# A change to a kernel

A Trainium2 kernel in raw Bass. Each change is traced through the code before it is run; then its result is given, and at the end why.

## The inputs

From the reference program:

~~~python
kernel_name = 'mk_recurrent_d2_jaxref_r8_0e0e1d'
~~~

The reference program's inputs, by name, type and shape:

~~~text
L0_attn_x: float32 [4, 1024, 128]
L0_attn_Wk: float32 [128, 128]
L0_attn_Wq: float32 [128, 128]
L0_attn_Wv: float32 [128, 128]
L0_attn_Wa: float32 [128, 128]
L0_attn_Wb: float32 [128, 128]
L0_ffn_w1_w: float32 [512, 128]
L0_ffn_w1_s: float32 [512]
L0_ffn_w2_w: float32 [512, 128]
L0_ffn_w2_s: float32 [512]
L0_ffn_h1_w: float32 [512, 512]
L0_ffn_h1_s: float32 [512]
L0_ffn_h2_w: float32 [512, 512]
L0_ffn_h2_s: float32 [512]
L0_ffn_w3_w: float32 [128, 512]
L0_ffn_w3_s: float32 [128]
L1_attn_Wq: float32 [128, 512]
L1_attn_bq: float32 [512]
L1_attn_Wk: float32 [128, 512]
L1_attn_bk: float32 [512]
L1_attn_Wv: float32 [128, 512]
L1_attn_bv: float32 [512]
L1_attn_Wo: float32 [512, 128]
L1_attn_bo: float32 [128]
L1_attn_alpha: float32 [8, 64]
L1_attn_aug_param: float32 [1, 8, 64]
L1_attn_ln_scale: float32 [128]
L1_attn_ln_bias: float32 [128]
L1_ffn_W_qkv: float32 [128, 384]
L1_ffn_b_qkv: float32 [384]
L1_ffn_W_gate: float32 [128, 8]
L1_ffn_b_gate: float32 [8]
L1_ffn_W_experts: float32 [8, 128, 128]
L1_ffn_b_experts: float32 [8, 128]
~~~

## The kernel

This version passes the check below. Parts that the changes do not touch are left out, as marked.

~~~python
from contextlib import ExitStack
import concourse.bass as bass
from concourse import mybir
ALU = mybir.AluOpType
ACT = mybir.ActivationFunctionType
F32 = mybir.dt.float32
F32R = mybir.dt.float32r
I32 = mybir.dt.int32
AX = mybir.AxisListType
P = 128
B, S, D = 4, 1024, 128
NT = S // P
CH = 512
NCH = S // CH
TPC = CH // P
HID = 512
KM = HID // P
H1, HD1 = 8, 64
HM, HDM = 16, 8
GH = 4
NG = HM // GH
E = 8
# ... lines 23 to 42 left out
HEAD_ROWS = (slice(64, 80), slice(96, 112))
# ... lines 44 to 53 left out
def side_piece(b, k_):
    what, i = SIDE.get(k_, ("", 0))
    return ("", 0) if what in ("xT", "r") and b == B - 1 else (what, i)
# ... lines 57 to 68 left out
CI, CO, CHD, CBM, CSEL, CMASK = 0, 128, 256, 288, 304, 816
NCST = 816 + NT * E
FW1, FW2, FH1, FH2, FW3 = 0, HID, 2 * HID, 2 * HID + KM * HID, 2 * HID + 2 * KM * HID
NFW = FW3 + KM * D
FW_PART = 2 * NFW // 3
FW_HALVES = (slice(0, FW_PART), slice(FW_PART, NFW))
LQ, LK, LV, LM, LG, LE = 0, HID, 2 * HID, 3 * HID, 3 * HID + 3 * D, 3 * HID + 3 * D + E
NLW = LE + E * D
class Signal:
    def __init__(self, ctx, nc, name, per, start=0, left_out=0):
        self.sem, self.per, self.name, self.given = ctx.enter_context(nc.semaphore(name)), per, name, 0
        self.start, self.left_out = start, left_out
    def at(self, b, k):
        return b * self.per + k + self.start
    def check(self):
        assert self.given == self.per * B - self.left_out, (self.name, self.given, self.per)
def build_program(nc, x, fw, lw, aw, wo, cst, cols, rows, bexp, out):
    with ExitStack() as ctx:
        def sb(name, shape, dt=F32):
            return ctx.enter_context(nc.sbuf_tensor(name, shape, dt))
        def sem(name):
            return ctx.enter_context(nc.semaphore(name))
        def sig(name, per=1, start=0, left_out=0):
            return Signal(ctx, nc, name, per, start, left_out)
        fw_sb = sb("fw_sb", [P, NFW], F32R)
        wblk = sb("wblk", [P, 2, HID])
        lw_hi, lw_lo = sb("lw_hi", [P, NLW], F32R), sb("lw_lo", [P, NLW], F32R)
        gh_hi, gh_lo = sb("gh_hi", [P, 2 * D], F32R), sb("gh_lo", [P, 2 * D], F32R)
        wo_sb = sb("wo_sb", [P, KM * D])
# ... lines 98 to 103 left out
        rows_sb = sb("rows_sb", [P, 4 * D + E])
# ... lines 105 to 107 left out
        flags = sb("flags", [P, 8])
        iflag = sb("iflag", [P, 2], I32)
        ident, ones = cst_sb[:, CI:CI + P], cst_sb[:, CO:CO + P]
        xres = sb("xres", [P, NT, D])
# ... lines 112 to 117 left out
        wk = sb("wk", [P, 4 * S])
# ... lines 119 to 123 left out
        bias_q = sb("bias_q", [P, NG])
# ... lines 125 to 128 left out
        mean, var, rstd, half, mean1, var1, rstd1, shift1 = (st[:, NT * i:NT * (i + 1)] for i in range(10, 18))
        xnv = xn[:, :].rearrange("p (t d) -> p t d", d=D)
# ... lines 131 to 134 left out
        s_nat = wk[:, 0:S]
        act32 = [wk[:, S + i * CH:S + (i + 1) * CH] for i in range(3)]
        uaug = wk[:, S + 3 * CH:S + 3 * CH + NT * (D + 1)].rearrange("p (t n) -> p t n", n=D + 1)
        negrow, shift = spl[0:1, 2, :], spl[:, 2, :]
        vaug4 = vaug[:, 0:NT * HM * (HDM + 1)].rearrange("p (t h n) -> p t h n", t=NT, n=HDM + 1)
        prods = [wk[:, (2 + u) * CH % (4 * S):(2 + u) * CH % (4 * S) + CH] for u in range(NCH * KM)]
        qz = sb("qz", [P, KM, S])
        v1 = [wk[:, 2 * S + i * CH:2 * S + (i + 1) * CH] for i in range(4)]
        g2, fin, xn0 = (qz[:, i, :].rearrange("p (t d) -> p t d", d=D) for i in (0, 1, 3))
        att, moe = (big[:, 1, i, :].rearrange("p (t d) -> p t d", d=D) for i in (2, 3))
        moe2 = wk[:, S:2 * S].rearrange("p (t d) -> p t d", d=D)
        oT = [wk[:, i * CH:(i + 1) * CH] for i in range(2)]
        late = cst_sb[:, CSEL:CSEL + 4 * P]
        attn, glog, rec = late[:, 0:NT * QUAD], late[:, NT * QUAD:NT * QUAD + NT * E], late[:, NT * QUAD + NT * E:NT * QUAD + NT * E + TPC * GH]
        q_st, k_st = hid[:, 0].rearrange("p a k n -> p (a k n)").rearrange("p (g n) -> p g n", g=NG), \
            hid[:, 1].rearrange("p a k n -> p (a k n)").rearrange("p (g n) -> p g n", g=NG)
# ... lines 151 to 154 left out
        in_quad = cst_sb[:, CBM:CBM + HM].rearrange("p (g r) -> p g r", r=GH)[:, :, GH - 1].unsqueeze(1).broadcast_to([P, NG, GH])
        ps = ctx.enter_context(nc.psum_tensor("ps", [P, 8, CH], F32))
        wblk_in = [sig("wblk_in%d" % i, 8 * len(W_BLOCKS)) for i in range(2)]
        wblk_used = sig("wblk_used", len(W_BLOCKS), 1)
        small_in, aw_in, lw_in, wo_in, fw_in = sem("small_in"), sem("aw_in"), sem("lw_in"), sem("wo_in"), [sem("fw_in0"), sem("fw_in1")]
        fw_hi_ok, lw_hi_ok, lw_ok, wide_ok, fw_dif = sem("fw_hi_ok"), sem("lw_hi_ok"), sem("lw_ok"), sem("wide_ok"), sem("fw_dif")
        bexp_in = sem("bexp_in")
        setup_v, setup_a, setup_p = sem("setup_v"), sem("setup_a"), sem("setup_p")
# ... lines 163 to 170 left out
        shift_zero = sig("shift_zero", 1, 1)
        l1_mm, l1_act, hid_hi, hid_lo = sig("l1_mm", 16), sig("l1_act", 8), sig("hid_hi", 24), sig("hid_lo", 24)
        sc_mm, sc_exp = sig("sc_mm", 16), sig("sc_exp", 16)
        pv_mm, pv_norm = sig("pv_mm", NT), sig("pv_norm", NT)
        h_mm, h_act = sig("h_mm", 16), sig("h_act", 16)
        w3_mm, w3_act, gnat_mm, res_ok = sig("w3_mm", 2), sig("w3_act", 2), sig("gnat_mm", 2), sig("res_ok", 2)
        ln_ok, var_ok, rstd_ok = sig("ln_ok", 2), sig("var_ok", 4), sig("rstd_ok", 4)
        var1_ok, rstd1_ok, stats1_ok, xn0_ok = (sig(n_, 1, 1, 1) for n_ in ("var1_ok", "rstd1_ok", "stats1_ok", "xn0_ok"))
        sg_ok = sig("sg_ok", 2)
        scan_ok, qs_ok, o_ok, sum_ok = sig("scan_ok", 8), sig("qs_ok", 8), sig("o_ok", 2), [sig("sum_ok0"), sig("sum_ok1")]
        qk_mm, q_copy, prod_ok = sig("qk_mm", 16), sig("q_copy", 8), sig("prod_ok", 8)
        hsT_mm, hsT_in = sig("hsT_mm", 2), sig("hsT_in", 2)
        hs_mm, hs_sub, hs_exp, attn_ok = sig("hs_mm", 2), sig("hs_sub"), sig("hs_exp"), sig("attn_ok")
        head_in = sig("head_in", 2)
        aT_mm, aT_hi, aT_lo = sig("aT_mm"), sig("aT_hi"), sig("aT_lo")
        frame_ok = sig("frame_ok")
        v_mm, v_copy, bc_mm, u1_ok = sig("v_mm", 8), sig("v_copy", 8), sig("bc_mm", 8), sig("u1_ok", 8)
        aug_ok, z_ok, o_mm = sig("aug_ok", 8), sig("z_ok", 8, 1), sig("o_mm", 2)
        o_norm, o_scaled, o_done = sig("o_norm"), sig("o_scaled"), sig("o_done")
        mq_mm, mq_hi, mq_lo = sig("mq_mm", 4), sig("mq_hi", 4), sig("mq_lo", 4)
        stk_mm, stk_ok = sig("stk_mm", 4), sig("stk_ok", 4)
        kfill_ok, qfill_ok = sig("kfill_ok", NG - 1), sig("qfill_ok", NG - 1)
        stk_in = [sig("stk_in%d" % i, 24 * 16) for i in range(1, NG)]
# ... lines 194 to 196 left out
        gen_mm, gen_mx, gen_T, gen_add = (sig("gen_mm", UNITS), sig("gen_mx", UNITS), sig("gen_T", NG * NT),
                                          sig("gen_add", NG * NT))
        ms_mm, ms_exp = sig("ms_mm", 2 * QUADS), sig("ms_exp", 2 * QUADS)
        mp_mm, oT_ok = sig("mp_mm", QUADS), sig("oT_ok", 2 * NG, 1)
        oN_mm, att_ok = sig("oN_mm", 2 * NG), sig("att_ok", 2 * NG, 1)
        comb_ok, cT_mm, cT_ok, eb_mm = sig("comb_ok"), sig("cT_mm"), sig("cT_ok"), sig("eb_mm", 2)
        eb_ok = sig("eb_ok", 2)
        ex_mm, ex_ok, msum_ok = sig("ex_mm", 2 * NT), sig("ex_ok", 2 * NT), sig("msum_ok", 1, 1)
        g2_ok, fin_ok = sig("g2_ok", 2), sig("fin_ok", 2, 1)
        stored = sig("stored", 32, 1)
        def col(name, k=0):
            return cols_sb[:, COL[name] + k:COL[name] + k + 1]
        def up(signal, ins, n=1):
            signal.given += n
            return ins.then_inc(signal.sem, n)
        def layer_norm_stats(v, step, own, src, tiles, mean_, eps):
            tl = slice(tiles[0], tiles[-1] + 1)
# ... lines 214 to 216 left out
            step(v.tensor_tensor(lnw[:, 0, tl], bn[:, tl, 1], bn[:, tl, 4], ALU.add))
            step(v.tensor_tensor(lnw[:, 1, tl], bn[:, tl, 1], bn[:, tl, 4], ALU.subtract))
            step(v.tensor_tensor(lnw[:, 2, tl], bn[:, tl, 2], bn[:, tl, 5], ALU.add))
            own()
            step(v.tensor_scalar(mean_[:, tl], lnw[:, 0, tl], 0.5, None, ALU.mult))
            step(v.scalar_tensor_tensor(lnw[:, 3, tl], lnw[:, 1, tl], 0.25, lnw[:, 1, tl], ALU.mult, ALU.mult))
            step(v.tensor_scalar(lnw[:, 2, tl], lnw[:, 2, tl], 1.0 / D, eps, ALU.mult, ALU.add))
            own()
        def var_terms(tiles):
            tl = slice(tiles[0], tiles[-1] + 1)
            return lnw[:, 2, tl], lnw[:, 3, tl]
        marks = {}
        block = ctx.enter_context(nc.Block())
        @block.sync
        def _(sp):
            def load_x(i):
                return sp.dma_start(xnext[:, :, :], x[bass.ds(i, 1)].rearrange("o (t p) d -> p (o t) d", p=P))
            load_x(0).then_inc(x_in.sem, 16)
            sp.dma_start(cst_sb[:, :], cst).then_inc(small_in, 16)
            sp.dma_start(cols_sb[:, :], cols).then_inc(small_in, 16)
            sp.dma_start(rows_sb[:, :], rows).then_inc(small_in, 16)
            sp.dma_start(xn[:, 0:5 * D], aw).then_inc(aw_in, 16)
            bigf = big[:, :, :, :].rearrange("p a g n -> p (a g n)")
            for i in range(2):
                sp.dma_start(bigf[:, FW_HALVES[i]], fw[:, FW_HALVES[i]]).then_inc(fw_in[i], 16)
            sp.dma_start(wk[:, 0:NLW], lw).then_inc(lw_in, 16)
            sp.dma_start(wo_sb[:, :], wo).then_inc(wo_in, 16)
            sp.wait_ge(setup_v, 1)
            for t in range(NT):
                sp.dma_start(bexp_sb[E * t:E * (t + 1), D * t:D * (t + 1)], bexp).then_inc(bexp_in, 16)
            sp.wait_ge(wide_ok, 1)
            wide = sp.value_load(iflag[0:1, 0:1], min_val=0, max_val=1)
            def weight_blocks(b, first, last):
                for n_ in range(first, last):
                    if n_ >= 2:
                        sp.wait_ge(wblk_used.sem, wblk_used.at(b, n_ - 1))
                    else:
                        sp.wait_ge(wblk_used.sem, wblk_used.at(b, 0))
                    at = W_BLOCKS[n_] * HID
                    sp.dma_start(wblk[:, n_ % 2, :], fw[:, at:at + HID]).then_inc(wblk_in[n_ % 2].sem, 16)
            for b in range(B):
                with sp.If(wide > 0):
                    weight_blocks(b, 0, 2)
                sp.wait_ge(shift_zero.sem, shift_zero.at(b, 0))
                sp.wait_ge(neg_ok.sem, neg_ok.at(b, 1))
                up(negrow_in, sp.dma_start(negrow[:, :].bitcast(F32), negT[:, :].bitcast(F32)), 16)
                with sp.If(wide > 0):
# ... lines 264 to 266 left out
                for j, which, first in ((1, 0, True), (1, 1, False), (0, 0, True), (0, 1, False)):
                    dst = (q_st, k_st)[j]
                    reps = ((0, 2), (1,))[which] if j == 0 else ((0, 1), (2,))[which]
                    if j == 1:
                        sp.wait_ge(kfill_ok.sem, kfill_ok.at(b, NG - 1))
                    else:
                        sp.wait_ge(qfill_ok.sem, qfill_ok.at(b, NG - 1))
                    if first:
                        sp.wait_ge(mq_hi.sem, mq_hi.at(b, 4))
                    else:
                        sp.wait_ge(mq_lo.sem, mq_lo.at(b, 4))
                    for g4 in range(1, NG):
                        for g in range(GH):
                            for r in reps:
                                to = QUAD * g + HDM * r
                                at = QUAD * g4 + HDM * g
                                up(stk_in[g4 - 1], sp.dma_start(dst[to:to + HDM, g4, :].bitcast(F32),
                                                                spl[at:at + HDM, 2 * j + which, :].bitcast(F32)), 16)
                sp.wait_ge(res_ok.sem, res_ok.at(b, 2))
                if b < B - 1:
                    up(x_in, load_x(b + 1), 16)
                for c in range(NCH):
                    sp.wait_ge(fin_ok.sem, fin_ok.at(b, c + 1))
                    o = out[bass.ds(b, 1)].rearrange("o (t p) d -> p (o t) d", p=P)
                    up(stored, sp.dma_start(o[:, c * TPC:(c + 1) * TPC, :], fin[:, c * TPC:(c + 1) * TPC, :]), 16)
            sp.wait_ge(x_in.sem, x_in.at(B, 0))
            sp.wait_ge(stored.sem, stored.at(B, 0))
        @block.vector
        def _(v):
            n = [0]
            def done(ins, mark=None):
                ins.then_inc(setup_v, 1)
                n[0] += 1
                if mark:
                    marks[mark] = n[0]
            def so_far():
                v.wait_ge(setup_v, n[0])
            bigf = big[:, :, :, :].rearrange("p a g n -> p (a g n)")
            done(v.memset(bexp_sb[:, :], 0.0), "bexp frame")
            done(v.memset(vaug[:, :], 0.0))
            so_far()
            done(v.memset(vaug4[:, :, :, HDM:HDM + 1], 1.0))
            v.wait_ge(x_in.sem, 16)
            layer_norm_stats(v, done, so_far, xnext, range(NT), mean1, LN_EPS)
            v.tensor_tensor(var1, *var_terms(range(NT)), ALU.add).then_inc(var1_ok.sem, 1)
            v.wait_ge(rstd1_ok.sem, 1)
            v.scalar_tensor_tensor(shift1, mean1, -1.0, rstd1, ALU.mult, ALU.mult).then_inc(stats1_ok.sem, 1)
            v.wait_ge(setup_p, 1)
            done(v.tensor_copy(xn[:, 5 * D:6 * D], ps[:, 0, 0:D]), "Wa Wk")
            v.wait_ge(setup_p, 2)
            done(v.tensor_copy(gh_hi[:, :], ps[:, 1, 0:2 * D]))
            so_far()
            done(v.tensor_tensor(gh_lo[:, :], ps[:, 1, 0:2 * D], gh_hi[:, :].bitcast(F32), ALU.subtract), "G and H")
            for c in range(NCH):
                v.wait_ge(x_hi.sem, c + 1)
                v.tensor_tensor(xt_lo[:, c * CH:(c + 1) * CH], ps[:, 4 + c, :], xt_hi[:, c * CH:(c + 1) * CH].bitcast(F32),
                                ALU.subtract).then_inc(x_lo.sem, 1)
            v.wait_ge(small_in, 48)
            done(v.tensor_copy(sel_r[0:QUAD, :], cst_sb[0:QUAD, CSEL:CSEL + 4 * P]))
            done(v.tensor_reduce(sm[:, 0, 0:H1], ident.rearrange("p (k j) -> p j k", j=H1), AX.X, ALU.add))
            so_far()
            done(v.tensor_copy(pick[:, :].rearrange("p (h n) -> p h n", n=HD1), sm[:, 0, 0:H1].unsqueeze(2).broadcast_to([P, H1, HD1])))
            done(v.tensor_reduce(low_rows[:, :], ident.rearrange("p (g r) -> p g r", r=QUAD)[:, :, H1:2 * H1], AX.XY, ALU.add, negate=True))
            done(v.tensor_copy(one_row[:, :], ident[:, 0:1].broadcast_to([P, P])))
            v.wait_ge(setup_a, 1)
            done(v.tensor_scalar(decay[:, KM:2 * KM], decay[:, 0:KM], -2.0, 2.0, ALU.mult, ALU.add))
# ... lines 333 to 362 stand in the diff
                def step(ins):
                    k[0] += 1
                    up(chain, ins)
                def own(but=0):
                    v.wait_ge(chain.sem, chain.at(b, k[0] - but))
                def normalise(src, dst, tiles):
                    for t in tiles:
                        ins = v.tensor_scalar(dst[:, t, :], src[:, t, :], mean[:, t:t + 1], rstd[:, t:t + 1],
                                              ALU.subtract, ALU.mult)
# ... lines 372 to 374 left out
                def split_rest(lo, hi, bank, c, sig_mm, n_mm, sig_hi, sig_lo):
                    v.wait_ge(sig_hi.sem, sig_hi.at(b, n_mm))
                    up(sig_lo, v.tensor_tensor(lo[:, c * CH:(c + 1) * CH], ps[:, bank, :],
                                               hi[:, c * CH:(c + 1) * CH].bitcast(F32), ALU.subtract))
                def split_hidden(n_, buf, m):
# ... lines 380 to 382 left out
                    up(hid_lo, v.tensor_tensor(hidden(buf, 1, m), src, hidden(buf, 0, m).bitcast(F32), ALU.subtract))
                own()
                def gate_unit(c, m):
# ... lines 386 to 388 left out
                    h_ = act32[n_ % 3]
                    step(v.scalar_tensor_tensor(h_, ps[:, L1_BANKS[c][m % 2] + 1, :], col("w2s", m), h_, ALU.mult, ALU.mult))
                    own()
                    split_hidden(n_, 2 * c, m)
                def row_maximum(t):
                    v.wait_ge(max_mm.sem, max_mm.at(b, t + 1))
                    bank = MAX_BANKS[t % 2]
# ... lines 396 to 401 stand in the diff
                def act_units(first, first_hid, buf):
                    for m in range(KM):
                        v.wait_ge(h_act.sem, h_act.at(b, first + m + 1))
                        split_hidden(first_hid + m, buf, m)
                def residual(c):
                    v.wait_ge(gnat_mm.sem, gnat_mm.at(b, c + 1))
                    own()
                    sl = slice(c * CH, (c + 1) * CH)
                    step(v.tensor_tensor(s_nat[:, sl], s_nat[:, sl], ps[:, GT_BANKS[c], :], ALU.mult))
                    own()
                    if c == 0:
                        v.wait_ge(fin_ok.sem, fin_ok.at(b, 0))
                    flat = lambda a_: a_[:, :, :].rearrange("p t d -> p (t d)")[:, sl]
                    up(res_ok, v.tensor_tensor(flat(xres), flat(xnext), s_nat[:, sl], ALU.add))
                    v.wait_ge(res_ok.sem, res_ok.at(b, c + 1))
                def divide(t):
# ... lines 418 to 421 left out
                    up(pv_norm, v.tensor_scalar(s_nat[:, t * D:(t + 1) * D], o[:, 0:D], mrow[:, 0:1], None, ALU.mult))
# ... lines 423 to 431 left out
                def block_stats(c):
                    tiles = range(c * TPC, (c + 1) * TPC)
                    layer_norm_stats(v, step, own, xres, tiles, mean, LN_EPS)
                    up(var_ok, v.tensor_tensor(var[:, tiles[0]:tiles[-1] + 1], *var_terms(tiles), ALU.add))
                def block_normalise(c):
                    v.wait_ge(rstd_ok.sem, rstd_ok.at(b, c + 1))
                    up(ln_ok, normalise(xres, xnv, range(c * TPC, (c + 1) * TPC)))
                def product(u, bank):
# ... lines 440 to 442 left out
                    up(prod_ok, v.scalar_tensor_tensor(prods[u], ps[:, bank, :], col("bk", m),
                                                       qz[:, m, c * CH:(c + 1) * CH], ALU.add, ALU.mult))
                def mq_rest(i):
                    c, j = i // 2, 1 - i % 2
                    v.wait_ge(mq_hi.sem, mq_hi.at(b, i + 1))
                    up(mq_lo, v.scalar_tensor_tensor(spl[:, 2 * j + 1, c * CH:(c + 1) * CH], ps[:, MQ_BANKS[i % 2], :],
                                                     col(("mbq", "mbk")[j]), spl[:, 2 * j, c * CH:(c + 1) * CH].bitcast(F32),
                                                     ALU.add, ALU.subtract))
                def mq_maximum(i):
                    c, j = i // 2, 1 - i % 2
                    v.wait_ge(mq_hi.sem, mq_hi.at(b, i + 1))
                    step(v.tensor_reduce(qk_max[:, 2 * j + c:2 * j + c + 1], spl[:, 2 * j, c * CH:(c + 1) * CH].bitcast(F32),
                                         AX.X, ALU.max, apply_absolute_value=True))
# ... lines 456 to 458 left out
                def values_in(i):
                    tl = slice(3 * i, min(3 * i + 3, NT))
                    n_ = tl.stop - tl.start
                    v.wait_ge(mv_mm.sem, mv_mm.at(b, i + 1))
                    src = ps[:, SIDE_BANK, 0:n_ * (D + E)].rearrange("p (t n) -> p t n", n=D + E)
                    step(v.tensor_tensor(
                        vaug4[:, tl, :, 0:HDM], src[:, :, 0:D].rearrange("p t (h n) -> p t h n", n=HDM),
                        rows_sb[:, 3 * D:4 * D].rearrange("p (h n) -> p h n", n=HDM).unsqueeze(1)
                        .broadcast_to([P, n_, HM, HDM]), ALU.add))
                    own()
                    up(mv_ok, v.tensor_tensor(glog3[:, tl, :], src[:, :, D:D + E],
                                              rows_sb[:, 4 * D:4 * D + E].unsqueeze(1).broadcast_to([P, n_, E]), ALU.add))
# ... lines 471 to 493 left out
                step(v.tensor_reduce(qk_max[:, 4:6], qk_max[:, 0:4].rearrange("p (j c) -> p j c", j=2), AX.X, ALU.max))
                own()
                step(v.scalar_tensor_tensor(qk_max[:, 6:7], qk_max[:, 4:5], -1.002, qk_max[:, 5:6], ALU.mult, ALU.mult))
                own()
                up(bnd_in, v.tensor_scalar(sm[:, 7, 0:HM], cst_sb[:, CBM:CBM + HM], qk_max[:, 6:7], None, ALU.mult))
# ... lines 499 to 502 left out
                step(v.tensor_reduce(flags[:, 1:2], bound, AX.X, ALU.min))
                own()
                step(v.tensor_scalar(flags[:, 2:3], flags[:, 1:2], -SAFE * HDM ** 0.5, None, ALU.is_ge))
                step(v.tensor_scalar(iflag[:, 1:2], flags[:, 1:2], -SAFE * HDM ** 0.5, None, ALU.is_lt))
                own()
                step(v.scalar_tensor_tensor(bias_w[:, :].rearrange("p (a g) -> p a g", g=GH),
                                            bound.rearrange("p (a g) -> p a g", g=GH), flags[:, 2:3], in_quad, ALU.mult, ALU.mult))
                own()
                up(bnd_ok, v.tensor_reduce(bias_q[:, :], bias_w[:, :].rearrange("p (a g) -> p a g", g=GH), AX.X, ALU.add))
# ... lines 512 to 514 left out
                need_max = v.value_load(iflag[0:1, 1:2], min_val=0, max_val=1)
# ... lines 516 to 526 left out
                def softmax8_shift(src, top, shifted, signal):
                    step(v.tensor_reduce(sm[:, top, 0:NT], src, AX.X, ALU.max))
                    own()
                    up(signal, v.tensor_tensor(w3d(shifted), src, over_e(top), ALU.subtract))
                def softmax8_divide(exp_done, of, to):
                    v.wait_ge(exp_done.sem, exp_done.at(b, 1))
                    step(v.tensor_reduce(sm[:, 3, 0:NT], w3d(of), AX.X, ALU.add))
# ... lines 534 to 546 left out
                def top_two():
                    gate, left = w3d(6), sm[:, 8, :]
                    for r in range(2):
# ... lines 550 to 559 left out
                        if r == 0:
                            step(v.scalar_tensor_tensor(left, sm[:, 9, :], -4.0, sm[:, 6, :], ALU.mult, ALU.add))
                            own()
                    step(v.tensor_tensor(sm[:, 9, :], sm[:, 9, :], sm[:, 10, :], ALU.add))
                    own()
                    up(comb_ok, v.tensor_tensor(sm[:, 11, :], sm[:, 6, :], sm[:, 9, :], ALU.mult))
                def value_copy(u):
                    m = u // NCH
# ... lines 568 to 570 left out
                    up(v_copy, v.tensor_scalar(v1[u % 4], ps[:, SIDE_BANK, :], decay[:, KM + m:KM + m + 1],
                                               decay[:, 2 * KM + m:2 * KM + m + 1], ALU.mult, ALU.add))
                def states(u):
                    m, c, chunk = u // NCH, u % NCH, v1[u % 4]
                    v.wait_ge(v_copy.sem, v_copy.at(b, u + 1))
                    v.wait_ge(bc_mm.sem, bc_mm.at(b, u + 1))
                    up(u1_ok, v.tensor_tensor(chunk, chunk, ps[:, SIDE_BANK, :], ALU.mult))
# ... lines 578 to 581 left out
                    up(scan_ok, v.tensor_tensor_scan(chunk, decay[:, m:m + 1].broadcast_to([P, CH]), chunk, init, ALU.mult, ALU.add))
                def experts(i):
# ... lines 584 to 588 left out
                    for q in range(E // 2):
                        e = h * (E // 2) + q
                        acc = (moe, moe2)[e % 2][:, t, :]
                        src, weight = ps[:, SIDE_BANK, q * D:(q + 1) * D], sm[:, 11, t * E + e:t * E + e + 1]
                        if e == 1:
                            ins = v.tensor_scalar(acc, src, weight, None, ALU.mult)
                        else:
                            if e >= 2:
                                own(1)
                            ins = v.scalar_tensor_tensor(acc, src, weight, acc, ALU.mult, ALU.add)
# ... lines 599 to 608 left out
                def attention_out(n_):
                    g4, c = n_ // NCH, n_ % NCH
                    v.wait_ge(oN_mm.sem, oN_mm.at(b, n_ + 1))
                    oN = ps[:, NAT_LAST_BANK if n_ == 2 * NG - 1 else SIDE_BANK, :].rearrange("p (i n) -> p i n", n=QUAD)
                    step(v.reciprocal(rec, oN[:, :, HDM]))
                    own()
                    up(att_ok, v.tensor_tensor(
                        att[:, c * TPC:(c + 1) * TPC, g4 * GH * HDM:(g4 + 1) * GH * HDM].rearrange("p t (h n) -> p t h n", n=HDM),
                        oN[:, :, 0:HDM].rearrange("p (t h) n -> p t h n", h=GH),
                        rec.rearrange("p (t h) -> p t h", h=GH).unsqueeze(3).broadcast_to([P, TPC, GH, HDM]), ALU.mult))
                def out_bias(c):
                    v.wait_ge(z_ok.sem, z_ok.at(b, 8))
                    v.wait_ge(o_mm.sem, o_mm.at(b, c + 1))
                    up(o_ok, v.tensor_tensor(xnv[:, c * TPC:(c + 1) * TPC, :], ps[:, SIDE_BANK, :].rearrange("p (t d) -> p t d", d=D),
                                             rows_sb[:, 0:D].unsqueeze(1).broadcast_to([P, TPC, D]), ALU.add))
                    v.wait_ge(o_ok.sem, o_ok.at(b, c + 1))
                every = range(NT)
                for k_ in range(CYCLES):
# ... lines 627 to 644 left out
                    elif what == "aT":
                        v.wait_ge(aT_hi.sem, aT_hi.at(b, 1))
                        up(aT_lo, v.scalar_tensor_tensor(heads_T, heads_T.bitcast(F32), low_rows[P // 2:P, 0:1],
                                                          ps[P // 2:P, SIDE_BANK, :], ALU.mult, ALU.add))
# ... lines 649 to 656 left out
                    elif what == "o" and i % TPC == TPC - 1:
                        out_bias(i // TPC)
                        layer_norm_stats(v, step, own, xnv, range(i + 1 - TPC, i + 1), mean, LN1_EPS)
                        ins = v.tensor_tensor(var[:, i + 1 - TPC:i + 1], *var_terms(range(i + 1 - TPC, i + 1)), ALU.add)
# ... lines 661 to 678 left out
                    if k_ == X_STATS_AT and b < B - 1:
                        v.wait_ge(x_in.sem, x_in.at(b, 32))
                        layer_norm_stats(v, step, own, xnext, every, mean1, LN_EPS)
                        up(var1_ok, v.tensor_tensor(var1, *var_terms(every), ALU.add))
                    if k_ == X_STATS_AT + 1 and b < B - 1:
                        v.wait_ge(rstd1_ok.sem, rstd1_ok.at(b, 1))
                        up(stats1_ok, v.scalar_tensor_tensor(shift1, mean1, -1.0, rstd1, ALU.mult, ALU.mult))
                    if O_NORM_AT <= k_ < O_NORM_AT + 4:
                        if k_ == O_NORM_AT:
                            v.wait_ge(rstd_ok.sem, rstd_ok.at(b, 4))
                        pair = range(2 * (k_ - O_NORM_AT), 2 * (k_ - O_NORM_AT) + 2)
                        ins = normalise(xnv, xnv, pair)
                        if k_ < O_NORM_AT + 3:
# ... lines 692 to 697 stand in the diff
                with nc.body("v_maxima_%d" % b, valid_engines=[v.engine]):
                    v.wait_ge(gnat_mm.sem, gnat_mm.at(b, 2))
                    v.memset(mbuf, 0.0).then_inc(frame_ok.sem, 1)
                    v.wait_ge(frame_ok.sem, frame_ok.at(b, 1))
                    for gt in range(NG * NT):
                        g4, t = gt // NT, gt % NT
                        for g in range(GH):
# ... lines 705 to 708 left out
                            v.tensor_reduce(mbuf[:, QUAD * g + 3 * HDM:QUAD * g + 3 * HDM + 1],
                                            ps[:, (0 if n_ % 2 == 0 else 2):(2 if n_ % 2 == 0 else 4), :],
                                            AX.XY, ALU.max, negate=True).then_inc(gen_mx.sem, 1)
                        v.wait_ge(gen_T.sem, gen_T.at(b, gt + 1))
                        qs = q_st[:, g4, t * P:(t + 1) * P]
                        v.tensor_tensor(qs, qs.bitcast(F32), ps[:, 4 + gt % 2, 0:P], ALU.add).then_inc(gen_add.sem, 1)
                    v.br("v_attend_%d" % b)
            nc.switch_bb("v_end")
        @block.gpsimd
        def _(g_):
            g_.memset(half, -0.5).then_inc(half_set, 1)
            g_.memset(shift.bitcast(I32), 0).then_inc(shift_zero.sem, 1)
            g_.wait_ge(half_set, 1)
# ... lines 722 to 728 stand in the diff
            for b in range(B):
                def inverse_root(c, n_):
                    tl = slice(c * TPC, (c + 1) * TPC)
                    g_.wait_ge(var_ok.sem, var_ok.at(b, n_))
                    up(rstd_ok, g_.tensor_tensor(rstd[:, tl], var[:, tl], half[:, tl], ALU.pow))
                for c in range(NCH):
                    inverse_root(c, c + 1)
                one24 = col("row24").broadcast_to([P, S])
                for g4 in range(1, NG):
                    g_.wait_ge(bnd_ok.sem, bnd_ok.at(b, 1))
                    up(qfill_ok, g_.tensor_tensor(q_st[:, g4, :], bias_q[:, g4:g4 + 1].broadcast_to([P, S]), one24, ALU.mult))
                for u in range(NCH * KM):
                    m, c = u // NCH, u % NCH
                    sl = slice(c * CH, (c + 1) * CH)
                    g_.wait_ge(aug_ok.sem, aug_ok.at(b, u + 1))
                    g_.wait_ge(scan_ok.sem, scan_ok.at(b, u + 1))
                    up(qs_ok, g_.tensor_tensor(qz[:, m, sl], qz[:, m, sl], v1[u % 4], ALU.mult))
                    g_.wait_ge(qs_ok.sem, qs_ok.at(b, u + 1))
                    up(z_ok, g_.tensor_tensor(qz[:, m, sl], qz[:, m, sl], xn[:, (u % 2) * CH:(u % 2 + 1) * CH], ALU.add))
                if b < B - 1:
                    g_.wait_ge(var1_ok.sem, var1_ok.at(b, 1))
                    up(rstd1_ok, g_.tensor_tensor(rstd1, var1, half, ALU.pow))
                for s_ in stk_in:
                    g_.wait_ge(s_.sem, s_.at(b, s_.per))
                for c in range(NCH):
                    inverse_root(c, c + 3)
                up(shift_zero, g_.memset(shift.bitcast(I32), 0))
                g_.wait_ge(o_norm.sem, o_norm.at(b, 1))
                up(o_scaled, g_.tensor_tensor(xnv, xnv, rows_sb[:, D:2 * D].unsqueeze(1).broadcast_to([P, NT, D]), ALU.mult))
                g_.wait_ge(o_scaled.sem, o_scaled.at(b, 1))
                up(o_done, g_.tensor_tensor(xnv, xnv, rows_sb[:, 2 * D:3 * D].unsqueeze(1).broadcast_to([P, NT, D]), ALU.add))
# ... lines 760 to 771 stand in the diff
                    g_.wait_ge(sg_ok.sem, sg_ok.at(b, c + 1))
                    up(fin_ok, g_.tensor_tensor(fin[:, tl, :], g2[:, tl, :], xres[:, tl, :], ALU.add))
        @block.scalar
        def _(a):
# ... lines 776 to 780 left out
            for s_ in (chain, wblk_used, msum_ok, fin_ok, stored, z_ok, oT_ok, att_ok):
# ... lines 782 to 784 left out
            a.activation(decay[:, 0:KM], cols_sb[:, COL["alpha"]:COL["alpha"] + KM], ACT.Sigmoid).then_inc(setup_a, 1)
            a.wait_ge(stats1_ok.sem, 1)
            normalise_next(xn0_ok.sem)
            for c in range(NCH):
# ... lines 789 to 804 stand in the diff
                    up(sig_hi, a.activation(hi[:, c * CH:(c + 1) * CH], ps[:, bank, :], ACT.Copy))
                for c in range(NCH):
                    a.wait_ge(u_mm.sem, u_mm.at(b, c + 1))
                    up(u_ok, a.activation(uaug[:, c * TPC:(c + 1) * TPC, 0:D],
                                          ps[:, 4 + c, :].rearrange("p (t d) -> p t d", d=D), ACT.Copy))
# ... lines 810 to 820 left out
                        a.wait_ge(h_mm.sem, h_mm.at(b, first + m + 1))
                        a.wait_ge(hid_lo.sem, hid_lo.at(b, n_ - 2))
                        up(h_act, a.activation(act32[n_ % 3], ps[:, banks[m], :], ACT.Gelu, scale=col(name, m)))
                def silu_g(c):
# ... lines 825 to 830 stand in the diff
                    a.wait_ge(sc_mm.sem, sc_mm.at(b, n_ + 1))
                    up(sc_exp, a.activation(big[:, h, jt // 2, (jt % 2) * CH:(jt % 2 + 1) * CH],
                                            ps[:, SC_BANKS[n_ % 4], :], ACT.Exp))
                silu_units(1)
                for c in range(NCH):
# ... lines 836 to 841 left out
                def q_unit(u, bank):
                    c, m = u // KM, u % KM
                    if u == 0:
                        a.wait_ge(fin_ok.sem, fin_ok.at(b, 0))
# ... lines 846 to 862 left out
                def augment(u):
                    m, c = u // NCH, u % NCH
# ... lines 865 to 874 left out
                for g4 in range(1, NG):
                    a.wait_ge(w3_mm.sem, w3_mm.at(b, 2))
                    up(kfill_ok, a.activation(k_st[:, g4, :], col("row24").broadcast_to([P, S]), ACT.Copy))
# ... lines 878 to 882 left out
                a.activation(mrow2[:, 0:1], ones[:, 0:1], ACT.Exp)
# ... lines 884 to 888 left out
                for k_ in range(CYCLES):
# ... lines 890 to 901 left out
                    elif what == "hs":
                        a.wait_ge(hsT_mm.sem, hsT_mm.at(b, i + 1))
                        up(hsT_in, a.activation(xn[:, i * CH:(i + 1) * CH], ps[:, SIDE_BANK, :], ACT.Copy))
                    elif what == "aT":
                        a.wait_ge(aT_mm.sem, aT_mm.at(b, 1))
                        up(aT_hi, a.activation(heads_T, ps[P // 2:P, SIDE_BANK, :], ACT.Copy))
# ... lines 908 to 920 left out
                    if X_NORM_AT <= k_ < X_NORM_AT + NT and b < B - 1:
# ... lines 922 to 929 left out
                for c in range(NCH):
                    a.wait_ge(sum_ok[c].sem, sum_ok[c].at(b, 1))
                    up(g2_ok, a.activation(qz[:, c // NCH, c * CH:(c + 1) * CH], big[:, 1, 2, c * CH:(c + 1) * CH], ACT.Silu))
        @block.tensor
        def _(t_):
            def mm(out_, lhsT, rhs, start, stop, **kw):
                return t_.matmul(out_, lhsT, rhs, start=start, stop=stop, **kw)
            def split3(out_, l_hi, l_lo, r_hi_, r_lo_, start=True, stop=True):
                mm(out_, l_hi, r_hi_, start, False)
                mm(out_, l_hi, r_lo_, False, False)
                return mm(out_, l_lo, r_hi_, False, stop)
            def with_high(out_, l_hi, l_lo, r_hi_):
                mm(out_, l_hi, r_hi_, True, False)
                mm(out_, l_lo, r_hi_, False, False)
            def full2(out_, w, r_hi_, r_lo_, start=True, stop=True):
                mm(out_, w, r_hi_.bitcast(F32), start, False)
                return mm(out_, w, r_lo_.bitcast(F32), False, stop)
            def transposes(src, bank, c):
                for i in range(TPC):
                    ins = t_.transpose(ps[:, bank, i * P:(i + 1) * P], src[:, c * TPC + i, :], ident)
# ... lines 950 to 952 left out
            mm(ps[:, 0, 0:D], waT, wkk, True, True).then_inc(setup_p, 1)
            mm(ps[:, 1, D:2 * D], wv, wbT, True, True)
            t_.wait_ge(setup_v, marks["Wa Wk"])
            mm(ps[:, 1, 0:D], wq, xn[:, 5 * D:6 * D], True, True).then_inc(setup_p, 1)
            t_.wait_ge(small_in, 48)
            t_.wait_ge(xn0_ok.sem, 1)
            for c in range(NCH):
                transposes(xn0, 4 + c, c)
            t_.wait_ge(setup_v, marks["G and H"])
            for c in range(NCH):
# ... lines 963 to 977 stand in the diff
                    return xt_hi[:, c * CH:(c + 1) * CH], xt_lo[:, c * CH:(c + 1) * CH]
                def tok(t):
                    return xt_hi[:, t * P:(t + 1) * P], xt_lo[:, t * P:(t + 1) * P]
                def lwp(at, n=P):
                    return lw_hi[:, at:at + n], lw_lo[:, at:at + n]
                def row_scores(t):
# ... lines 984 to 986 left out
                    for c in range(NCH):
                        ins = mm(ps[:, bank + c, :], spl[:, 0, t * P:(t + 1) * P], xT(c)[0], True, True)
# ... lines 989 to 991 left out
                t_.wait_ge(oT_ok.sem, oT_ok.at(b, 0))
                t_.wait_ge(r_lo.sem, r_lo.at(b, 0))
                row_scores(1)
                for t in range(NT):
# ... lines 996 to 1001 stand in the diff
                    s_ = wblk_in[n_ % 2]
                    t_.wait_ge(s_.sem, s_.at(b, 16 * (n_ // 2 + 1)))
                def l1_unit(c, m, general):
                    if m >= 2:
# ... lines 1006 to 1009 left out
                    for i, base in enumerate((FW1, FW2)):
                        bank = ps[:, L1_BANKS[c][m % 2] + i, :]
                        w = slice(base + m * P, base + (m + 1) * P)
                        if general:
                            ins = full2(bank, wblk[:, i, m * P:(m + 1) * P], *xT(c))
                        else:
                            mm(bank, fw_sb[:, w], xT(c)[0], True, False)
                            ins = mm(bank, fw_sb[:, w], xT(c)[1], False, True)
# ... lines 1018 to 1020 left out
                def dense(base, width, buf, banks, first_hid, general, block, signal, mcount, between=None):
                    for kk in range(KM):
# ... lines 1023 to 1025 left out
                        for m in range(mcount):
                            w = slice(base + kk * width + m * P, base + kk * width + (m + 1) * P)
# ... lines 1028 to 1032 left out
                            else:
                                mm(o_, fw_sb[:, w], h_hi, kk == 0, False)
                                ins = mm(o_, fw_sb[:, w], h_lo, False, kk == KM - 1)
# ... lines 1036 to 1041 left out
                def score_products(n_):
                    h, jt = n_ // NT, n_ % NT
                    sl = slice(h * CH, (h + 1) * CH)
                    split3(ps[:, SC_BANKS[n_ % 4], :], *tok(jt), spl[:, 0, sl], spl[:, 1, sl], True, False)
                def first_layer(general):
                    t_.wait_ge(att_ok.sem, att_ok.at(b, 0))
# ... lines 1048 to 1058 left out
                with t_.If(wide > 0):
# ... lines 1060 to 1064 left out
                for n_ in range(2 * NT):
# ... lines 1066 to 1070 left out
                    up(sc_mm, mm(ps[:, SC_BANKS[n_ % 4], :], one_row[:, :], shift[:, h * CH:(h + 1) * CH], False, True))
                def g_transposes(c):
                    t_.wait_ge(w3_act.sem, w3_act.at(b, c + 1))
                    for i in range(TPC):
                        ins = t_.transpose(ps[:, GT_BANKS[c], i * P:(i + 1) * P], gT[:, c * CH + i * P:c * CH + (i + 1) * P], ident)
                    ins.then_inc(gnat_mm.sem, 1)
                def attend(t):
                    if t >= 2:
                        t_.wait_ge(pv_norm.sem, pv_norm.at(b, t - 1))
                    h = t // TPC
                    if t % TPC == 0:
                        t_.wait_ge(sc_exp.sem, sc_exp.at(b, (h + 1) * NT))
                    for jt in range(NT):
                        at = (jt % 2) * CH + (t % TPC) * P
                        ins = mm(ps[:, PV_BANKS[t], 0:D + 1], big[:, h, jt // 2, at:at + P], uaug[:, jt, :], jt == 0, jt == NT - 1)
                    ins.then_inc(pv_mm.sem, 1)
                def mlp_rest(general):
# ... lines 1088 to 1110 left out
                    transposes(xnv, T_BANKS[0], 0)
                    dense(FW3, D, 1, W3_BANKS[1:2], 20, general, 21, w3_mm, 1)
                with t_.If(wide > 0):
# ... lines 1114 to 1118 left out
                def mq_units(c):
# ... lines 1120 to 1123 left out
                    for i, j in enumerate((1, 0)):
                        up(mq_mm, mm(ps[:, MQ_BANKS[i], :], lwp(LM + j * D)[0], xT(c)[1], False, True))
# ... lines 1126 to 1129 left out
                def stack(i):
                    c, j = i // 2, 1 - i % 2
                    t_.wait_ge(mq_lo.sem, mq_lo.at(b, i + 1))
                    bank, sl = ps[:, STK_BANKS[i], :], slice(c * CH, (c + 1) * CH)
                    mm(bank, sel_r[0:QUAD, 2 * j * P:(2 * j + 1) * P], spl[0:QUAD, 2 * j, sl], True, False)
# ... lines 1135 to 1140 left out
                t_.wait_ge(lw_ok, 1)
# ... lines 1142 to 1179 left out
                t_.wait_ge(gen_add.sem, gen_add.at(b, NG * NT))
# ... lines 1181 to 1213 left out
                def side_free(k_):
# ... lines 1215 to 1218 left out
                    elif what == "nat":
                        t_.wait_ge(att_ok.sem, att_ok.at(b, i + 1))
# ... lines 1221 to 1230 left out
                    elif what == "o":
                        t_.wait_ge(o_ok.sem, o_ok.at(b, i // TPC + 1))
# ... lines 1233 to 1399 left out
        for which, reps in enumerate(((0, 2), (1,), (0, 1), (2,))):
# ... lines 1401 to 1416 left out
~~~

## The check

Each version is built for the chip and then run in the instruction-level simulator with its race detector on. The run must end, and the outputs must be finite and agree with the reference within bounds. A version can fail by a data race, a semaphore race, a deadlock, NaN or inf, wrong values, a read of memory that it has not written, or a refusal by the build. The simulator fills memory that was never written with NaN and refuses most reads of bytes that still belong to an earlier tile.

## Change 1, to the kernel above

~~~diff
--- before.py
+++ after.py
@@ -333,30 +333,30 @@
             done(v.tensor_scalar(half_aug[:, :], cols_sb[:, COL["aug"]:COL["aug"] + KM], 0.5, None, ALU.mult))
             so_far()
             done(v.tensor_tensor(decay[:, 2 * KM:3 * KM], decay[:, KM:2 * KM], cols_sb[:, COL["bv"]:COL["bv"] + KM], ALU.mult))
-            for i in range(2):
-                h_ = FW_HALVES[i]
-                if i == 0:
-                    v.wait_ge(fw_hi_ok, 1)
-                    done(v.tensor_tensor(bigf[:, h_], bigf[:, h_], fw_sb[:, h_].bitcast(F32), ALU.subtract))
-                    so_far()
-                else:
-                    v.wait_ge(fw_dif, 1)
-                done(v.tensor_reduce(flags[:, 4 + i:5 + i], bigf[:, h_], AX.X, ALU.max, apply_absolute_value=True))
             for c in range(NCH):
                 v.wait_ge(r_hi.sem, c + 1)
                 v.tensor_tensor(spl[:, 1, c * CH:(c + 1) * CH], ps[:, c, :], spl[:, 0, c * CH:(c + 1) * CH].bitcast(F32),
                                 ALU.subtract).then_inc(r_lo.sem, 1)
-            so_far()
-            done(v.tensor_tensor(flags[:, 0:1], flags[:, 4:5], flags[:, 5:6], ALU.max), "flags")
-            v.wait_ge(setup_p, 3)
-            v.tensor_scalar(iflag[:, 0:1], ps[:, 2, 0:1], 0.0, None, ALU.is_gt).then_inc(wide_ok, 1)
-            v.wait_ge(wide_ok, 1)
             v.wait_ge(wo_in, 16)
             done(v.tensor_scalar(wo_sb[:, :], wo_sb[:, :], 0.5, None, ALU.mult), "half Wo")
-            v.wait_ge(setup_p, 4)
-            done(v.tensor_tensor(rows_sb[:, 0:D], rows_sb[:, 0:D], ps[:, 0, 0:D], ALU.add))
-            so_far()
-            v.wait_ge(lw_ok, 1)
+            def weight_flags():
+                for i in range(2):
+                    h_ = FW_HALVES[i]
+                    if i == 0:
+                        v.wait_ge(fw_hi_ok, 2)
+                        done(v.tensor_tensor(bigf[:, h_], bigf[:, h_], fw_sb[:, h_].bitcast(F32), ALU.subtract))
+                        so_far()
+                    else:
+                        v.wait_ge(fw_dif, 1)
+                    done(v.tensor_reduce(flags[:, 4 + i:5 + i], bigf[:, h_], AX.X, ALU.max, apply_absolute_value=True))
+                so_far()
+                done(v.tensor_tensor(flags[:, 0:1], flags[:, 4:5], flags[:, 5:6], ALU.max), "flags")
+                v.wait_ge(setup_p, 3)
+                v.tensor_scalar(iflag[:, 0:1], ps[:, 0, 0:1], 0.0, None, ALU.is_gt).then_inc(wide_ok, 1)
+                v.wait_ge(setup_p, 4)
+                done(v.tensor_tensor(rows_sb[:, 0:D], rows_sb[:, 0:D], ps[:, 1, 0:D], ALU.add))
+                v.wait_ge(wide_ok, 1)
+                so_far()
             attended = ExitStack()
             for b in range(B):
                 k = [0]
@@ -396,6 +396,10 @@
                     up(row_max, v.tensor_reduce(mx[:, t:t + 1], ps[:, bank:bank + 2, :], AX.XY, ALU.max))
                 for t in range(NT):
                     row_maximum(t)
+                    if b == 0 and t == 1:
+                        weight_flags()
+                if b == 0:
+                    v.wait_ge(lw_ok, 1)
                 step(v.memset(uaug[:, :, D:D + 1], 1.0))
                 v.wait_ge(maxT.sem, maxT.at(b, 1))
                 up(neg_ok, v.tensor_scalar(negT[:, :], ps[0:NT, 6, 0:P], -1.0, None, ALU.mult))
@@ -692,6 +696,15 @@
                             step(ins)
                         else:
                             up(o_norm, ins)
+            tl = slice(TPC, NT)
+            v.wait_ge(msum_ok.sem, msum_ok.at(B - 1, 1))
+            v.wait_ge(att_ok.sem, att_ok.at(B - 1, 2 * NG))
+            up(sum_ok[1], v.tensor_tensor(att[:, tl, :], att[:, tl, :], moe[:, tl, :], ALU.add))
+            v.wait_ge(o_done.sem, o_done.at(B - 1, 1))
+            v.wait_ge(g2_ok.sem, g2_ok.at(B - 1, 2))
+            up(sg_ok, v.tensor_tensor(g2[:, tl, :], g2[:, tl, :], xnv[:, tl, :], ALU.mult))
+            v.wait_ge(sg_ok.sem, sg_ok.at(B - 1, 2))
+            up(fin_ok, v.tensor_tensor(fin[:, tl, :], g2[:, tl, :], xres[:, tl, :], ALU.add))
             v.br("v_end")
             attended.close()
             for b in range(B):
@@ -722,7 +735,7 @@
             g_.wait_ge(var1_ok.sem, 1)
             g_.tensor_tensor(rstd1, var1, half, ALU.pow).then_inc(rstd1_ok.sem, 1)
             bigf, h_ = big[:, :, :, :].rearrange("p a g n -> p (a g n)"), FW_HALVES[1]
-            g_.wait_ge(fw_hi_ok, 2)
+            g_.wait_ge(fw_hi_ok, 1)
             g_.tensor_tensor(bigf[:, h_], bigf[:, h_], fw_sb[:, h_].bitcast(F32), ALU.subtract).then_inc(fw_dif, 1)
             g_.wait_ge(lw_hi_ok, 1)
             g_.tensor_tensor(lw_lo[:, :], wk[:, 0:NLW], lw_hi[:, :].bitcast(F32), ALU.subtract).then_inc(lw_ok, 1)
@@ -760,12 +773,12 @@
                 g_.wait_ge(ex_ok.sem, ex_ok.at(b, 2 * NT))
                 up(msum_ok, g_.tensor_tensor(moe, moe, moe2, ALU.add))
                 g_.wait_ge(msum_ok.sem, msum_ok.at(b, 1))
-                for c in range(NCH):
+                for c in range(NCH if b < B - 1 else 1):
                     tl = slice(c * TPC, (c + 1) * TPC)
                     g_.wait_ge(att_ok.sem, att_ok.at(b, 2 * NG - 1 + c))
                     up(sum_ok[c], g_.tensor_tensor(att[:, tl, :], att[:, tl, :], moe[:, tl, :], ALU.add))
                 g_.wait_ge(o_done.sem, o_done.at(b, 1))
-                for c in range(NCH):
+                for c in range(NCH if b < B - 1 else 1):
                     tl = slice(c * TPC, (c + 1) * TPC)
                     g_.wait_ge(g2_ok.sem, g2_ok.at(b, c + 1))
                     up(sg_ok, g_.tensor_tensor(g2[:, tl, :], g2[:, tl, :], xnv[:, tl, :], ALU.mult))
@@ -789,16 +802,16 @@
                 a.wait_ge(xT_mm.sem, c + 1)
                 a.activation(xt_hi[:, c * CH:(c + 1) * CH], ps[:, 4 + c, :], ACT.Copy).then_inc(x_hi.sem, 1)
             bigf = big[:, :, :, :].rearrange("p a g n -> p (a g n)")
-            for i in range(2):
-                a.wait_ge(fw_in[i], 16)
-                a.activation(fw_sb[:, FW_HALVES[i]], bigf[:, FW_HALVES[i]], ACT.Copy).then_inc(fw_hi_ok, 1)
-            a.wait_ge(lw_in, 16)
-            a.activation(lw_hi[:, :], wk[:, 0:NLW], ACT.Copy).then_inc(lw_hi_ok, 1)
+            a.wait_ge(fw_in[1], 16)
+            a.activation(fw_sb[:, FW_HALVES[1]], bigf[:, FW_HALVES[1]], ACT.Copy).then_inc(fw_hi_ok, 1)
             for c in range(NCH):
                 a.wait_ge(r_mm.sem, c + 1)
                 a.activation(spl[:, 0, c * CH:(c + 1) * CH], ps[:, c, :], ACT.Copy).then_inc(r_hi.sem, 1)
+            a.wait_ge(fw_in[0], 16)
+            a.activation(fw_sb[:, FW_HALVES[0]], bigf[:, FW_HALVES[0]], ACT.Copy).then_inc(fw_hi_ok, 1)
+            a.wait_ge(lw_in, 16)
+            a.activation(lw_hi[:, :], wk[:, 0:NLW], ACT.Copy).then_inc(lw_hi_ok, 1)
             a.wait_ge(lw_ok, 1)
-            a.wait_ge(wide_ok, 1)
             for b in range(B):
                 def split_head(hi, bank, c, sig_mm, n_mm, sig_hi):
                     a.wait_ge(sig_mm.sem, sig_mm.at(b, n_mm))
@@ -825,6 +838,8 @@
                     a.wait_ge(w3_mm.sem, w3_mm.at(b, c + 1))
                     up(w3_act, a.activation(gT[:, c * CH:(c + 1) * CH], ps[:, W3_BANKS[c], :], ACT.Silu, scale=col("w3s")))
                 a.wait_ge(msum_ok.sem, msum_ok.at(b, 0))
+                if b == 0:
+                    a.wait_ge(wide_ok, 1)
                 silu_units(0)
                 for n_ in range(2 * NT):
                     h, jt = n_ // NT, n_ % NT
@@ -963,15 +978,6 @@
                 t_.wait_ge(x_lo.sem, c + 1)
                 sl = slice(c * CH, (c + 1) * CH)
                 split3(ps[:, c, :], gh_hi[:, 0:D], gh_lo[:, 0:D], xt_hi[:, sl], xt_lo[:, sl]).then_inc(r_mm.sem, 1)
-            t_.wait_ge(setup_v, marks["flags"])
-            mm(ps[:, 2, 0:1], ones, flags[:, 0:1], True, True).then_inc(setup_p, 1)
-            t_.wait_ge(wide_ok, 1)
-            mm(ps[:, 3, 0:1], ones, flags[:, 0:1], True, True)
-            t_.wait_ge(setup_v, marks["half Wo"])
-            for m in range(KM):
-                ins = mm(ps[:, 0, 0:D], ones, wo_sb[:, m * D:(m + 1) * D], m == 0, m == KM - 1)
-            ins.then_inc(setup_p, 1)
-            wide = t_.value_load(iflag[0:1, 0:1], min_val=0, max_val=1)
             attended = ExitStack()
             for b in range(B):
                 def xT(c):
@@ -996,6 +1002,16 @@
                     ins = split3(ps[:, 4 + t // TPC, (t % TPC) * D:(t % TPC + 1) * D], *tok(t), gh_hi[:, D:2 * D], gh_lo[:, D:2 * D])
                     if t % TPC == TPC - 1:
                         up(u_mm, ins)
+                    if b == 0 and t == TPC + 1:
+                        t_.wait_ge(setup_v, marks["flags"])
+                        mm(ps[:, 0, 0:1], ones, flags[:, 0:1], True, True).then_inc(setup_p, 1)
+                        t_.wait_ge(setup_v, marks["half Wo"])
+                        for m in range(KM):
+                            ins = mm(ps[:, 1, 0:D], ones, wo_sb[:, m * D:(m + 1) * D], m == 0, m == KM - 1)
+                        ins.then_inc(setup_p, 1)
+                        t_.wait_ge(wide_ok, 1)
+                        mm(ps[:, 0, 0:1], ones, ones[:, 0:1], True, True)
+                        wide = t_.value_load(iflag[0:1, 0:1], min_val=0, max_val=1)
                     if t % 2 == 1:
                         row_scores(2 + t // 2)
                 def block_wait(n_):
~~~

### Trace

1. The diff in order.
 - Vector setup: the flag code leaves the preamble and becomes `weight_flags()`. It waits `fw_hi_ok` 2 and reads `ps[:,0,0:1]` and `ps[:,1,0:D]` in place of banks 2 and 0.
 - Vector, b=0: `weight_flags()` runs after `row_maximum(1)`; `lw_ok` is waited after all the maxima.
 - Vector tail after the last batch: new half c=1 on `att`, `moe`, `g2`, `xnv`, `xres`, `fin`; increments `sum_ok[1]`, `sg_ok`, `fin_ok`.
 - GpSimd: waits `fw_hi_ok` 1; last-batch loops run for c=0 only.
 - Scalar: weight half 1 is rounded first, then `r_hi`, half 0, `lw_hi`; the `wide_ok` wait moves to before `silu_units(0)`.
 - Tensor: the flag and bias matmuls move to b=0, t=5, in banks 0 and 1.

2. Does each weight half still have the right count? Scalar increments `fw_hi_ok` to 1 after half 1, and to 2 after half 0. GpSimd subtracts `FW_HALVES[1]` at 1, and the vector engine subtracts `FW_HALVES[0]` at 2. Both increments come from one strict FIFO engine, so the counts name the right halves. The reduce of half 1 waits `fw_dif` 1. Closed.

3. Is `wk` overwritten while it holds `lw`? NLW = 1536+384+8+1024 = 2952, and `uaug` begins at 1024+1536 = 2560, so they overlap. Scalar keeps `a.wait_ge(lw_ok, 1)` before the batch loop. The vector memset of `uaug[:, :, D:D + 1]` follows the new `lw_ok` wait. Row maxima write `mx`. Both `uaug` writers are held.

4. Can the moved startup work deadlock? Tensor at t=5 has issued row scores 2 and 3 (after t=1 and t=3), needing at most the maxima of tiles 0 and 1 if two slots rotate. The vector engine has done those before `weight_flags`. That needs scalar's two halves and GpSimd's difference; scalar needs `r_mm`, already issued by Tensor. Tensor then gives `setup_p` 3 and 4 before it waits `wide_ok`, and the vector engine gives `wide_ok` after 3. No cycle appears.

5. Do banks 0 and 1 still hold unread row scores at t=5? Tiles 2 and 3 are unread then, and `MAX_BANKS` is left out. The old code gives indirect evidence: its vector read `ps[:, 0, 0:D]` after `setup_p` 4, and no printed Tensor wait for that read stood before row scores 0 and 1. A slot containing bank 0 would have collided there unless an unseen line guarded it. Banks 4 and 5 hold `u`, which suggests pairs 2-3 and 6-7. The old r results in banks 0 and 1 are read before `r_lo`, and Tensor waits that. The value of `MAX_BANKS` itself is not printed; no fault is established here.

6. Are the new matmul results read safely? `ones` is [128,128] and `flags[:, 0:1]` one column: bank 0 output is [128,1]. Bank 1 takes 128 columns over four matmuls with start at m=0. The dummy matmul rewrites bank 0 only after `wide_ok`, which the vector read of bank 0 increments. The vector read of bank 1 ends before its `so_far()` closes, and `row_maximum(2)` comes later. `marks["flags"]` is set while the vector program is built, ahead of Tensor's. Tensor's `wide` is loaded before the first printed `If`.

7. Scalar's later `wide_ok` wait: exp writes into `big` come after it, and `wide_ok` follows the reductions of both halves of `big`. Lines 810 to 820 are left out; nothing printed before the wait reads a flag or `big`.

8. Tail, `sum_ok[1]`, b=3. GpSimd's range is 1, so it increments only `sum_ok[0]`. The vector engine gives `sum_ok[1]` its fourth increment after `msum_ok` and `att_ok.at(3, 8)`. The count is 4 of 4, from one engine in this batch; scalar waits on 4. Closed.

9. Tail, `sg_ok`, per 2, start 0. Batches 0 to 2 give 6, all from GpSimd. In batch 3 GpSimd c=0 gives one increment, and the vector engine's `up(sg_ok, v.tensor_tensor(g2[:, tl, :], ...))` gives the other. GpSimd then runs `g_.wait_ge(sg_ok.sem, sg_ok.at(b, c + 1))` with value 3*2+0+1 = 7. Can the vector increment be the seventh? Its waits are `msum_ok`, `att_ok`, `o_done.at(3,1)` and `g2_ok.at(3,2)`. `o_done` comes before GpSimd's c=0 product in GpSimd's own queue and says nothing about that product. `g2_ok` 8 is given by scalar after `sum_ok[0]` and `sum_ok[1]`, neither of which follows GpSimd's `sg_ok` multiply. So both products can be in flight, and either can bring the count from 6 to 7.

10. If the vector product ends first, GpSimd's wait for 7 passes while its own multiply of `g2` tiles 0 to 3 may be running. The next GpSimd instruction reads those tiles for `fin`. The Trainium skill's GPSIMD Engine Reference says consecutive Pool instructions are no barrier between the Q7 cores and that completion gates only what waits on the semaphore, so queue order does not restore the meaning of this wait.

11. The vector wait `sg_ok.at(3, 2)` = 8 needs both increments and is sound on its own. `fin_ok` (per 2, start 1) repeats the shape: sync waits 3*2+1+1 = 8 before storing c=0 of `fin`. The count stands at 7 after batch 2. The vector sum of tiles 4 to 7 waits for `sg_ok` 8, which implies both products but not GpSimd's `fin` sum of tiles 0 to 3. Either `fin_ok` increment can be the eighth, so the store of c=0 may read `fin` before GpSimd has written it. Totals are still 8 increments per signal, so `check()` sees nothing and no wait starves.

12. Weighing: the startup moves show no printed fault, apart from the unseen `MAX_BANKS`. The tail splits two counting semaphores between two engines with no order between the increments, and intermediate values 7 of `sg_ok` and 8 of `fin_ok` can be met by the wrong one. This holds on every schedule as a lack of order, and `sg_ok` meets it first. The underlying unsafe reads of `g2` and `fin` are consequences of it and could be reported as a data race instead. Values would probably come out right if GpSimd happened to finish first, so the forecast is a report by the race detector on the semaphore.

Verdict before the run: it fails with a semaphore race (chance of passing: 7 in 100).

### Result

The version failed with a semaphore race.

~~~text
SemaphoreRace: DVE (I-3521) increments semaphore 156:sg_ok from 7 to 8 and is not ordered after Pool (I-5267)'s wait for it >= 7, which can be met by Pool (I-5265) (incremented it to 7) and also by this update: on hardware the wait may pass after either.
~~~

## Trying a fix

Step 9 found this: DVE I-3521 is the tail's `sg_ok` product, I-5265 GpSimd's c=0 product, I-5267 its wait for 7. Step 11 names the `fin_ok` twin. Each vector increment must follow GpSimd's; a vector wait on GpSimd's count supplies that without new semaphores.

~~~diff
--- before.py
+++ after.py
@@ -703,6 +703,8 @@
             v.wait_ge(o_done.sem, o_done.at(B - 1, 1))
             v.wait_ge(g2_ok.sem, g2_ok.at(B - 1, 2))
+            v.wait_ge(sg_ok.sem, sg_ok.at(B - 1, 1))
             up(sg_ok, v.tensor_tensor(g2[:, tl, :], g2[:, tl, :], xnv[:, tl, :], ALU.mult))
             v.wait_ge(sg_ok.sem, sg_ok.at(B - 1, 2))
+            v.wait_ge(fin_ok.sem, fin_ok.at(B - 1, 1))
             up(fin_ok, v.tensor_tensor(fin[:, tl, :], g2[:, tl, :], xres[:, tl, :], ALU.add))
             v.br("v_end")
~~~

The vector engine now passes `sg_ok` 7 and `fin_ok` 8 only on GpSimd's own increments, so its increments to 8 and 9 are ordered after those that the other waits count. Totals are unchanged. GpSimd's c=0 work waits for neither vector increment, so no cycle appears. The vector half still runs on the vector engine. The remaining risk is a hidden startup fault around the unprinted `MAX_BANKS`; passing is likely. Chance of passing: 85 in 100.

The patched version passed the check.

The pass confirms that the vector waits close the `sg_ok` race; both waits were run together, so the `fin_ok` one is not proven alone, and the patched version was not run on a chip. It cures the fault with more order than the data need: the vector product no longer overlaps GpSimd's, nor the final sums each other. "must follow GpSimd's" is too strong: separate semaphores would also do.

## Why change 1 failed

The message applies this rule: an increment that a wait did not count, but that could also meet it, must be ordered after the wait or after the increments that it counted. Before the change GpSimd made both increments of `sg_ok` and of `fin_ok` in each batch, and each product was followed by its own wait.

A chip could be harmed, mostly through `fin_ok` (not run): the store of `fin` tiles 0 to 3 could start while GpSimd's sum is unfinished. Early passage of `sg_ok` itself looks milder, since GpSimd's product and sum use the same partitions on the same cores.

The trace in hindsight. The forecast was right. Step 9 decided it: count 6, wait 7, two unordered producers, as the message prints. Recounted, NLW is 2952, `uaug` begins at 2560, and `fin_ok` goes from 7 to the awaited 8.

Step 10 is right that the wait no longer means that GpSimd's product has ended, but the page that it cites does not carry over to the read of `g2`: the GPSIMD page describes a reader on a different core, whereas both GpSimd instructions cover all partitions from 0, so each core reads what it wrote. So that page does not support step 12 in counting the read of `g2` among the unsafe reads. The clear exposure is step 11, the store of `fin`; the patched version removes it with the vector wait for `fin_ok.at(B - 1, 1)`.

Step 5 rested on the left-out `MAX_BANKS` and an inference from old code. The patched version keeps the moved matmuls in banks 0 and 1 and passes, which settles the doubt for the simulator only. Step 7 is false in saying that nothing printed before the wait reads `big`: Scalar's setup roundings into `fw_sb` read it through `bigf`. They do no harm, since each waits for its `fw_in`, and the exp writes come after Scalar's wait for `wide_ok`, which the vector engine gives after it has waited `fw_hi_ok` 2.

To carry over. When part of a loop's work moves to another engine, recount every intermediate wait on each shared semaphore, not just the total: if two unordered engines can supply the same count, the wait no longer names its producer.
